# A change to a kernel

A Trainium2 kernel in Tile for eight cores. Each change is traced through the code before it is run; then its result is given, and at the end why.

## The inputs

From the reference program:

~~~python
kernel_name = 'mk_adaln_ffn_d2_seqx_r8_6ee376'
~~~

The reference program's inputs, by name, type and shape, before any split over the cores:

~~~text
x: bfloat16 [32, 128, 128]
fside_BxS_0: bfloat16 [32, 128]
cond_1024: bfloat16 [32, 128]
L0_cond_coeffs: bfloat16 [3, 3, 3]
L0_ffn_Wg: bfloat16 [128, 8]
L0_ffn_bg: bfloat16 [8]
L0_ffn_W1: bfloat16 [8, 128, 256]
L0_ffn_b1: bfloat16 [8, 256]
L0_ffn_W2: bfloat16 [8, 256, 128]
L0_ffn_b2: bfloat16 [8, 128]
L1_cond_Wx: bfloat16 [128, 128]
L1_cond_Wh: bfloat16 [128, 128]
L1_cond_b: bfloat16 [128]
L1_ffn_ln_scale: bfloat16 [128]
L1_ffn_ln_bias: bfloat16 [128]
L1_ffn_gate_w: bfloat16 [8, 128]
L1_ffn_Wg: bfloat16 [8, 128, 256]
L1_ffn_Wu: bfloat16 [8, 128, 256]
L1_ffn_Wd: bfloat16 [8, 256, 128]
L1_ffn_sWg: bfloat16 [128, 256]
L1_ffn_sWu: bfloat16 [128, 256]
L1_ffn_sWd: bfloat16 [256, 128]
~~~

## The kernel

This version passes the check below. Parts that the changes do not touch are left out, as marked.

~~~python
import numpy as np
import ml_dtypes
from concourse import bass, mybir
F32 = mybir.dt.float32
BF = mybir.dt.bfloat16
FP16 = mybir.dt.float16
AF = mybir.ActivationFunctionType
OP = mybir.AluOpType
AX = mybir.AxisListType
E = 8
D = 128
NB = 32
W = 2 * NB
SWEEPS = 5
TOL = 2.0 ** -9
POOL_I = ((), (4, 6))
def input_shard_spec():
    b = ("core_a", "core_b", "hbm")
    return {
        "x": (b, None, None),
        "fside_BxS_0": (b, None),
        "cond_1024": (b, None),
    }
def _bc(ap, n):
    return ap.unsqueeze(len(ap.shape)).to_broadcast(list(ap.shape) + [n])
def _top2_gates(nc, pool, pre, lg, inv_t, eps, gt, w):
    v = nc.vector
    t3 = lambda n: pool.tile([128, 2, E], F32, name=pre + n)
    t2 = lambda n: pool.tile([128, 2], F32, name=pre + n)
    z, s2, rd = t2("z"), t2("s2"), t2("rd")
    mx, d, th, sel, den, ex, es = (t3(n) for n in "mx d th sel den ex es".split())
    for r in range(2):
        v.max(out=mx[:, r, :], in_=lg[:, r, :])
    yield
    w.tensor_tensor(d[:], lg, _bc(mx[:, :, 0], E), OP.subtract)
    v.tensor_tensor(sel[:], lg, _bc(mx[:, :, 1], E), OP.is_ge)
    yield
    nc.scalar.activation(th[:], d[:], AF.Tanh, scale=0.5 * inv_t)
    yield
    w.tensor_scalar(den[:], th[:], -1.0, 1.0, OP.mult, OP.add)
    yield
    v.reciprocal(den[:], den[:])
    w.tensor_scalar(ex[:], th[:], 1.0, None, OP.add)
    yield
    w.tensor_tensor(ex[:], ex[:], den[:], OP.mult)
    yield
    w.tensor_tensor(es[:], ex[:], sel[:], OP.mult)
    yield
    v.tensor_reduce(z[:], ex[:], AX.X, OP.add)
    v.tensor_reduce(s2[:], es[:], AX.X, OP.add)
    yield
    v.scalar_tensor_tensor(rd[:], z[:], float(eps), s2[:], OP.mult, OP.add)
    yield
    v.reciprocal(rd[:], rd[:])
    yield
    w.tensor_tensor(gt, es[:], _bc(rd[:], E), OP.mult)
    yield
def kernel(tc, ins, outs):
    nc = tc.nc
    out = outs[0]
    v, s, pe, g = nc.vector, nc.scalar, nc.tensor, nc.gpsimd
# ... lines 62 to 73 left out
    with tc.sbuf_pool(name="const", bufs=1) as cp, tc.sbuf_pool(name="work", bufs=1) as wp, \
            tc.sbuf_pool(name="rot", bufs=3) as rp, tc.psum_pool(name="ps", bufs=1) as pp:
        def bank(i, shape=(128, 512), dt=F32, name="bk"):
            return pp.tile(list(shape), dt, name=name, tag=f"k{i}", bufs=1)
        s.preload_act_table(AF.Gelu)
        f, c = ins["fside_BxS_0"], ins["cond_1024"]
        FC = [cp.tile([36, 128], BF, name=f"FC{i}") for i in range(2)]
        nc.sync.dma_start(out=FC[1][:], in_=c[:, :].unsqueeze(1).to_broadcast([4, 9, 128]))
        CT = cp.tile([128, 152], BF, name="CT")
        nc.scalar.dma_start(out=CT[:], in_=const_d[:])
        nc.sync.dma_start(out=FC[0][:], in_=f[:, :].unsqueeze(1).to_broadcast([4, 9, 128]))
        I = CT[:, 0:128]
        mk = CT[0:36, 128:152].bitcast(F32)
        cf = cp.tile([36, 3], BF, name="cf")
# ... lines 88 to 90 left out
        X = [cp.tile([128, 2, D], BF, name=f"X{h}") for h in range(2)]
        xv_ = [ins["x"][2 * h:2 * h + 2, :, :].flatten().rearrange("(p r d) -> p r d", p=128, r=2) for h in range(2)]
        Wx = cp.tile([128, 128], BF, name="Wx")
        Wh = cp.tile([128, 128], BF, name="Wh")
        nc.scalar.dma_start(out=X[0][:], in_=xv_[0])
        nc.scalar.dma_start(out=Wx[:], in_=ins["L1_cond_Wx"][:, :])
        dz = cp.tile([128, 512], BF, name="dz")
        v.memset(dz[:], 0.0)
        bpad = cp.tile([128, 128], BF, name="bpad")
        v.memset(bpad[:], 0.0)
        bgp = cp.tile([128, 2, E], BF, name="bgp")
# ... lines 102 to 104 left out
        W1 = cp.tile([128, E, 256], BF, name="W1")
        W2 = cp.tile([128, E, 2, D], BF, name="W2")
        w1v = ins["L0_ffn_W1"][:, :, :].rearrange("e d h -> d e h")
        w2v = ins["L0_ffn_W2"][:, :, :].rearrange("e (p c) d -> p e c d", c=2)
        b1r = cp.tile([8, 256], BF, name="b1r")
        b2r = cp.tile([8, D], BF, name="b2r")
# ... lines 111 to 117 left out
        Wg0 = cp.tile([128, E], BF, name="Wg0")
        nc.gpsimd.dma_start(out=Wg0[:], in_=ins["L0_ffn_Wg"][:, :])
        nc.gpsimd.dma_start(out=bgp[0:1, :, :], in_=ins["L0_ffn_bg"][:].unsqueeze(0).to_broadcast([2, E]).unsqueeze(0))
        hc4 = cp.tile([4, 128], BF, name="hc4")
        nc.gpsimd.dma_start(out=hc4[:], in_=c[:, :])
        gw = cp.tile([128, 8], BF, name="gw")
        ln = cp.tile([128, 2], BF, name="ln")
# ... lines 125 to 128 left out
        Wg = cp.tile([128, 9, 256], BF, name="Wg")
        Wu = cp.tile([128, 9, 256], BF, name="Wu")
        Wd = cp.tile([128, 9, 2, D], BF, name="Wd")
# ... lines 132 to 137 left out
        e0 = cp.tile([128, 128], BF, name="e0")
        v.memset(e0[:], 0.0)
        v.memset(e0[0:1, :], 1.0)
        ones16 = cp.tile([128, 256], BF, name="ones16")
        v.memset(ones16[:], 1.0)
        one1 = cp.tile([128, 1], FP16, name="one1")
        v.memset(one1[:], 1.0 / 128)
        epst = cp.tile([128, 1], F32, name="epst")
        v.memset(epst[:], 1e-5)
        Cm = cp.tile([128, 128], BF, name="Cm")
        g.tensor_scalar(Cm[:], I, 1.0 / 128, None, OP.subtract)
        mh = cp.tile([128, 2], F32, name="mh")
        g.memset(mh[:], -0.5)
        m128 = cp.tile([128, 128], F32, name="m128")
        g.memset(m128[:], 1.0 / 128)
        F36 = cp.tile([36, 3, 128], BF, name="F36")
        G36 = cp.tile([36, 2, 256], BF, name="G36")
        b1T = cp.tile([128, 2, 8], F32, name="b1T")
        h0T = cp.tile([128, 4], FP16, name="h0T")
# ... lines 157 to 159 left out
        for h, z in enumerate((a, b)):
            z.h = h
            z.xT = cp.tile([128, 256], BF, name=f"xT{h}")
            z.dW = cp.tile([128, 256], BF, name=f"dW{h}")
            z.gt0 = cp.tile([128, 2, E], F32, name=f"gtA{h}")
            z.gt1 = cp.tile([128, 2, E], F32, name=f"gtB{h}")
            z.yT = cp.tile([128, 256], BF, name=f"yT{h}")
            z.xp = cp.tile([128, 256], FP16, name=f"xp{h}")
            z.H = cp.tile([128, 256], FP16, name=f"H{h}")
            z.ends = [cp.tile([128, 2, NB + 1], FP16, name=f"end{h}{i}") for i in range(2)]
            z.mine = cp.tile([128, 2, D], BF, name=f"mine{h}")
            z.yp, z.u, z.hh, z.oe, z.pr = None, {}, {}, {}, {}
        y1 = [wp.tile([36, 128], BF, name=f"y1{i}") for i in range(2)]
        y2 = [wp.tile([36, 128], BF, name=f"y2{i}") for i in range(2)]
        def warm(n, k=0, cols=512):
            wz = bank(k, name="wz")
            for _ in range(n):
                pe.matmul(wz[:, 0:cols], dz[:, 0:128], dz[:, 0:cols], start=True, stop=True)
        def powers():
            s.activation(y1[0][:], FC[0][:], AF.Identity, scale=mk[:, 0:1], bias=mk[:, 1:2])
            s.activation(y2[0][:], FC[0][:], AF.Identity, scale=mk[:, 2:3], bias=mk[:, 3:4])
            v.tensor_scalar(y1[1][:], FC[1][:], mk[:, 4:5], mk[:, 5:6], OP.mult, OP.add)
            v.tensor_scalar(y2[1][:], FC[1][:], mk[:, 6:7], mk[:, 7:8], OP.mult, OP.add)
            gtab(0)
            gtab(1)
            for i in (2, 1, 0):
                v.scalar_tensor_tensor(F36[:, i, :], y1[0][:], cf[:, i:i + 1], y2[0][:], OP.mult, OP.mult)
        def gtab(n):
            gv = G36[:, n // 2].rearrange("p (c n q) -> p n c q", c=2, n=2)[:, n % 2]
            v.scalar_tensor_tensor(gv, y1[1][:].rearrange("p (q c) -> p c q", c=2), mk[:, 8 + n:9 + n],
                                   y2[1][:].rearrange("p (q c) -> p c q", c=2), OP.mult, OP.mult)
        def transp(z):
            wps = bank((1, 4)[z.h], (128, 256), BF, name="wps")
            for r in range(2):
                pe.transpose(wps[:, r * 128:(r + 1) * 128], X[z.h][:, r, :], I)
            s.copy(z.xT[:], wps[:])
        def cond(z):
# ... lines 197 to 202 left out
            ta = wp.tile([128, 256], F32, name=f"ta{h}")
# ... lines 204 to 211 left out
        def router0(z):
# ... lines 213 to 216 left out
            for r in range(2):
                pe.matmul(lp[:, r, :], z.dW[:, r * 128:(r + 1) * 128], Wg0[:], start=False, stop=r == 1,
                          skip_group_check=True)
            lg = wp.tile([128, 2, E], F32, name=f"lg{h}")
            v.tensor_copy(lg[:], lp[:])
            yield
            yield from _top2_gates(nc, wp, f"a{h}", lg[:], 1.0 / 5.0, 1e-9, z.gt0[:], (v, g)[z.h])
            z.gb = wp.tile([128, 2, E], BF, name=f"gb0{h}")
            (v, g)[z.h].tensor_copy(z.gb[:], z.gt0[:])
            yield
        def gates_t(z):
            gTp = bank((6, 7)[z.h], (8, 256), name="gTp")
            for r in range(2):
                pe.matmul(gTp[:, r * 128:(r + 1) * 128], z.gb[:, r, :], I, start=True, stop=True)
            z.gT = wp.tile([8, 256], BF, name=f"gT{z.h}")
            v.tensor_copy(z.gT[:], gTp[:])
        def up0(z, e):
            z.u[e] = bank(e % 2, (128, 2, 256), name="u")
            z.hh[e] = rp.tile([128, 2, 256], BF, name="h0", tag="h0", bufs=5)
            for cc in range(2):
                pe.matmul(z.u[e][:, cc, :], W1[:, e, cc::2], z.dW[:], start=True, stop=True)
        def gelu0(z, e, cc):
            s.activation(z.hh[e][:, cc, :], z.u[e][:, cc, :], AF.Gelu, bias=b1T[:, cc, e:e + 1])
        def down0(z, e):
            if e >= 6:
                z.oe[e] = bank(((3, 4), (2, 3))[z.h][e - 6], (128, 2, D), name="oe")
                dst = z.oe[e]
            else:
                if e % 2 == 0:
                    z.oe[e] = bank(((3, 4, 2), (2, 3, 4))[z.h][e // 2], (128, 2, 2, D), name="oe")
                dst = z.oe[e - e % 2][:, e % 2]
            hh = z.hh.pop(e)
            for r in range(2):
                for cc in range(2):
                    pe.matmul(dst[:, r, :], hh[:, cc, r * 128:(r + 1) * 128], W2[:, e, cc, :],
                              start=cc == 0, stop=cc == 1)
        def prod0(z, e):
            n = 1 if e >= 6 else 2
            z.pr[e] = rp.tile([128, n, 2, D], BF, name="pr", tag="pr")
            gv_ = z.gt0[:, :, e:e + n].rearrange("p r e -> p e r")
            src = z.oe.pop(e)[:]
            v.tensor_tensor(z.pr[e][:], src.unsqueeze(1) if n == 1 else src, _bc(gv_, D), OP.mult)
        def accum0(z, e):
            if z.yp is None:
                z.yp = bank(7, (128, 256), name="yp")
            pr = z.pr.pop(e)
            for k in range(1 if e >= 6 else 2):
                for r in range(2):
                    pe.matmul(z.yp[:, r * 128:(r + 1) * 128], pr[:, k, r, :], I, start=e + k + r == 0, stop=False,
                              skip_group_check=True)
        def experts0(z):
            up0(z, 0)
            yield
            for e in range(E):
                gelu0(z, e, 0)
                if e + 1 < E:
                    up0(z, e + 1)
                else:
                    up0(b, 0)
                if e == 6:
# ... lines 277 to 283 left out
                gelu0(z, e, 1)
                z.u.pop(e)
                if 0 < e < 7:
                    down0(z, e - 1)
# ... lines 288 to 293 left out
        def tail0(z):
            accum0(z, 4)
            yield
            pe.matmul(z.yp[:], b2r[:], z.gT[:], start=False, stop=False, skip_group_check=True)
            accum0(z, 6)
            yield
# ... lines 300 to 304 left out
            for ch in range(2):
                pe.matmul(z.ps[:, 2 * ch:2 * ch + 2], Wx[:], yv[:, ch], start=False, stop=False, skip_group_check=True)
                yield
            xp = bank(6 if z.h == 0 else 1, (128, 256), name="xp")
            pe.matmul(xp[:], Wx[:], z.xT[:], start=True, stop=False)
            pe.matmul(xp[:], bpad[:], ones16[:], start=False, stop=False)
            pe.matmul(xp[:], Wx[:], z.yT[:], start=False, stop=True)
            v.tensor_scalar(z.xp[:], xp[:], 60000.0, -60000.0, OP.min, OP.max)
            yield
        def classes(ap):
            return ap.rearrange("p (c n q ch) -> p ch c n q", c=2, n=2, ch=2)
        def sweep_bank(z, stop, k):
            ps = bank(k, (128, 8, 2, NB), name="step")
            xv = classes(z.xT[:])
            for ch in range(2):
                pe.matmul(ps[:, 2 * ch:2 * ch + 2], Wx[:], xv[:, ch], start=ch == 0, stop=False, skip_group_check=True)
            pe.matmul(ps[:, 0:4], bpad[:], ones16[:], start=False, stop=stop, skip_group_check=True)
            return ps
        def cls(ap, k):
            return ap.rearrange("p (c n q ch) -> p c ch n q", c=2, n=2, ch=2)[:, k % 2, k // 2]
        def steps(z, ps, prev, last, end, mid=None):
            for k in range(4):
                if prev is not None:
                    pe.matmul(ps[:, k], Wh[:], prev, start=False, stop=True, skip_group_check=True)
                if last:
                    dst = cls(z.H[:], k)
                elif k == 3:
                    dst = end[:, :, 1:1 + NB]
                else:
                    st = rp.tile([128, 2, NB], FP16, name="st", tag=f"st{z.h}")
                    dst = st[:]
                if k == 3 and mid:
                    mid()
                s.activation(dst, ps[:, k], AF.Tanh)
                prev = dst
                yield
        def guess(z):
            yield from steps(z, sweep_bank(z, True, 2 + z.h), None, False, z.ends[1])
        def fill(z, ps):
            xv = classes(z.xp[:])
            for ch in range(2):
                pe.matmul(ps[:, 2 * ch:2 * ch + 2], I, xv[:, ch], start=ch == 0, stop=False, skip_group_check=True)
        def rnn(z):
            for w in range(SWEEPS):
                h0, h1 = (slice(4 * q, 4 * q + 4) for q in (w % 2, 1 - w % 2))
                yield from steps(z, z.ps[:, h0], z.ends[(w + 1) % 2][:, :, 0:NB], w == SWEEPS - 1, z.ends[w % 2],
                                 (lambda: fill(z, z.ps[:, h1])) if w < SWEEPS - 1 else None)
        def verify(zs):
            d = wp.tile([128, 2, 2, NB - 1], F32, name="vd")
            cn = wp.tile([128, 2], F32, name="vc")
            for z in zs:
                v.tensor_tensor(d[:, z.h], cls(z.H[:], 3)[:, :, 0:NB - 1], z.ends[SWEEPS % 2][:, :, 1:NB], OP.subtract)
                v.tensor_reduce(cn[:, z.h:z.h + 1], d[:, z.h].rearrange("p n q -> p (n q)"), AX.X, OP.max,
                                apply_absolute_value=True)
                v.tensor_scalar(cn[:, z.h:z.h + 1], cn[:, z.h:z.h + 1], TOL, None, OP.is_le)
                yield
            vp = b.rl[0:1, 300:301]
            for z in zs:
                pe.matmul(vp, cn[:, z.h:z.h + 1], m128[:, 0:1], start=False, stop=z.h == 1, skip_group_check=True)
            bad = wp.tile([1, 1], mybir.dt.int32, name="bad")
            v.tensor_scalar(bad[:], vp, 2.0, None, OP.is_lt)
            a.flag = nc.values_load(bad[:], skip_runtime_bounds_check_because="only compared with 0")
            yield
        def redo(zs, k):
            wg, wu = (t[:].rearrange("p e (j c) -> p c e j", c=2) for t in (Wg, Wu))
            flat = lambda ap: ap.rearrange("p a j -> p (a j)")
            with tc.If(a.flag != 0):
                for z in zs:
                    st = z.ends[SWEEPS % 2]
                    with tc.For_i(0, NB, 1):
                        ps = bank(k, (128, 8, 2, NB), name="step")
                        fill(z, ps)
                        prev = st[:, :, 0:NB]
                        for q in range(4):
                            pe.matmul(ps[:, q], Wh[:], prev, start=False, stop=True, skip_group_check=True)
                            prev = cls(z.H[:], q)
                            s.activation(prev, ps[:, q], AF.Tanh)
                        v.tensor_copy(st[:, :, 1:1 + NB], prev)
                    fgt = wp.tile([128, 2, 9], F32, name=f"fw{z.h}")
                    drain(router1(z, k, v, fgt[:, :, 0:E], "f"))
                    v.memset(fgt[:, :, E:E + 1], 1.0 - z.h)
                    sa = wp.tile([128, 2, D], F32, name=f"fa{z.h}")
                    yb = bank(k, (128, 2, D), name="fy")
                    for r in range(2):
                        pe.matmul(yb[:, r, :], z.yT[:, r * 128:(r + 1) * 128], I, start=True, stop=True)
                    v.tensor_copy(sa[:], yb[:])
                    fg = wp.tile([128, 2, 256], BF, name=f"fg{z.h}")
                    ft = wp.tile([128, 2, 256], BF, name=f"ft{z.h}")
                    with tc.For_i(0, 9, 1) as e:
                        gp = bank(k, (128, 2, 256), name="fgp")
                        for cc in range(2):
                            pe.matmul(gp[:, cc, :], flat(wg[:, cc, bass.ds(e, 1), :]), z.H[:], start=True, stop=True)
                        s.activation(fg[:], gp[:], AF.Silu)
                        up = bank(k, (128, 2, 256), name="fup")
                        for cc in range(2):
                            pe.matmul(up[:, cc, :], flat(wu[:, cc, bass.ds(e, 1), :]), z.H[:], start=True, stop=True)
                        v.tensor_tensor(ft[:], fg[:], up[:], OP.mult)
                        po = bank(k, (128, 2, D), name="fo")
                        for r in range(2):
                            for cc in range(2):
                                pe.matmul(po[:, r, :], ft[:, cc, r * 128:(r + 1) * 128],
                                          flat(Wd[:, bass.ds(e, 1), cc, :]), start=cc == 0, stop=cc == 1)
                        for r in range(2):
                            v.scalar_tensor_tensor(sa[:, r, :], po[:, r, :], fgt[:, r, bass.ds(e, 1)], sa[:, r, :],
                                                   OP.mult, OP.add)
                    if z.h == 0:
                        v.tensor_tensor(z.mine[:], sa[:], X[0][:], OP.add)
                        continue
                    hi, lo = fix[:, 0], fix[:, 1]
                    sv = sa[:].rearrange("p r d -> p (r d)")
                    v.tensor_copy(hi, sv)
                    v.tensor_tensor(lo, sv, hi, OP.subtract)
                    v.memset(z.yT[:], 0.0)
                    v.memset(Wd[:, 0:E], 0.0)
        def consts1():
            gs = cp.tile([128, 8], F32, name="gs")
            g.tensor_tensor(gs[:], gw[:], ln[:, 0:1].to_broadcast([128, 8]), OP.mult)
            gp = cp.tile([128, 2, 8], BF, name="gsp")
            g.tensor_copy(gp[:, 0], gs[:])
            g.tensor_tensor(gp[:, 1], gs[:], gp[:, 0], OP.subtract)
            lnb = cp.tile([128, 128], BF, name="lnb")
# ... lines 426 to 429 left out
            pe.matmul(cps[:, 0], Cm[:], gp[:, 1], start=False, stop=True, skip_group_check=True)
            pe.matmul(cps[:, 1], lnb[:], gw[:], start=False, stop=True, skip_group_check=True)
            yield
            v.tensor_copy(Rt[:, 0:8], cps[:, 0])
            v.tensor_tensor(Rt[:, 8:16], cps[:, 0], Rt[:, 0:8], OP.subtract)
            v.tensor_copy(cb[:], cps[:, 1])
            yield
        fix = cp.tile([128, 2, 256], BF, name="fix")
        g.memset(fix[:], 0.0)
        Rt = cp.tile([128, 16], BF, name="Rt")
        cb = cp.tile([128, 8], F32, name="cb")
        def router1(z, k, w, gt, pre=""):
            h = f"{pre}{z.h}"
            bk = z.rl = bank(k, name="rl")
            hc, rl = bk[:, 0:256], bk[:, 256:274].rearrange("p (r x) -> p r x", r=2)
            pe.matmul(hc, Cm[:], z.H[:], start=True, stop=True, skip_group_check=True)
            yield
            sq = wp.tile([128, 256], FP16, name=f"sq{h}")
            s.activation(sq[:], hc, AF.Square)
            yield
            for r in range(2):
                cs = slice(r * 128, (r + 1) * 128)
                pe.matmul(rl[:, r, 0:8], z.H[:, cs], Rt[:, 0:8], start=False, stop=False, skip_group_check=True)
                pe.matmul(rl[:, r, 0:8], z.H[:, cs], Rt[:, 8:16], start=False, stop=True, skip_group_check=True)
            for r in range(2):
                pe.matmul(rl[:, r, 8:9], sq[:, r * 128:(r + 1) * 128], one1[:], start=False, stop=True,
                          skip_group_check=True)
            yield
            var = wp.tile([128, 2], F32, name=f"var{h}")
            s.activation(var[:], rl[:, :, 8], AF.Identity, bias=epst[:])
            yield
            g.tensor_tensor(var[:], var[:], mh[:], OP.pow)
            yield
            lg = wp.tile([128, 2, E], F32, name=f"lgb{h}")
            for r in range(2):
                v.scalar_tensor_tensor(lg[:, r, :], rl[:, r, 0:8], var[:, r:r + 1], cb[:], OP.mult, OP.add)
            yield
            yield from _top2_gates(nc, wp, f"b{h}", lg[:], 1.0, 1e-5, gt, w)
        class L1:
            def __init__(self, z):
                self.z, h = z, z.h
                self.order = ([8] + list(range(8)), list(range(8)) + [8])[h]
                self.gb, self.ub = ((0, 2), (2, 0))[h], ((1, 3), (3, 1))[h]
                self.gp, self.up, self.sg, self.t, self.oe = {}, {}, {}, {}, {}
                z.pend, z.acc = {}, None
            def G(self, i):
                p = self.gp[i] = bank(self.gb[i % 2], (128, 2, 256), name="gp")
                for cc in range(2):
                    pe.matmul(p[:, cc, :], Wg[:, self.order[i], cc::2], self.z.H[:], start=True, stop=True)
            def U(self, i):
                p = self.up[i] = bank(self.ub[i % 2], (128, 2, 256), name="up")
                for cc in range(2):
                    pe.matmul(p[:, cc, :], Wu[:, self.order[i], cc::2], self.z.H[:], start=True, stop=True)
            def S(self, i):
                self.sg[i] = rp.tile([128, 2, 256], BF, name="sg", tag="sg")
                s.activation(self.sg[i][:], self.gp.pop(i)[:], AF.Silu)
            def T(self, i):
                t = self.t[i] = rp.tile([128, 2, 256], BF, name="t1", tag="t1", bufs=4)
                if i in POOL_I[self.z.h]:
                    us = rp.tile([128, 2, 256], BF, name="us", tag="us")
                    s.copy(us[:], self.up.pop(i)[:])
                    g.tensor_tensor(t[:], self.sg.pop(i)[:], us[:], OP.mult)
                else:
                    v.tensor_tensor(t[:], self.sg.pop(i)[:], self.up.pop(i)[:], OP.mult)
            def acc(self):
                z = self.z
                z.acc = bank(7, (128, 2, D), name="acc")
                for r in range(2):
                    pe.matmul(z.acc[:, r, :], z.yT[:, r * 128:(r + 1) * 128], I, start=r == 0, stop=False,
                              skip_group_check=True)
                for q in range(2 * z.h):
                    pe.matmul(z.acc[:].rearrange("p r d -> p (r d)"), I, fix[:, q], start=False, stop=False,
                              skip_group_check=True)
            def D(self, i):
                e, t = self.order[i], self.t.pop(i)
                if e < 8 and e % 2 == 0:
                    self.oe[e // 2] = bank(4 + e // 2 % 2, (128, 2, 2, D), name="oe1")
                for r in range(2):
                    for cc in range(2):
                        dst = self.z.acc[:, r, :] if e == 8 else self.oe[e // 2][:, e % 2, r, :]
                        pe.matmul(dst, t[:, cc, r * 128:(r + 1) * 128], Wd[:, e, cc, :], start=e < 8 and cc == 0,
                                  stop=e < 8 and cc == 1, skip_group_check=e == 8)
            def P(self, k):
                p = self.z.pend[k] = rp.tile([128, 2, 2, D], BF, name="pr1", tag="pr")
                gv_ = self.z.gt1[:, :, 2 * k:2 * k + 2].rearrange("p r e -> p e r")
                v.tensor_tensor(p[:], self.oe.pop(k)[:], _bc(gv_, D), OP.mult)
            def A(self, k):
                p = self.z.pend.pop(k)
                for q in range(2):
                    pe.matmul(self.z.acc[:].rearrange("p r d -> p (r d)"), I, p[:, q].rearrange("p r d -> p (r d)"),
                              start=False, stop=k == 3 and q == 1, skip_group_check=True)
            def fin(self):
                v.tensor_tensor(self.z.mine[:], self.z.acc[:], X[self.z.h][:], OP.add)
        def ship(z):
            h = z.h
            every = cp.tile([128, 8, 256], BF, name=f"every{h}")
            with tc.collective(replica_groups=[list(range(8))], shared_outs=[every[:]], sems=1) as cc_:
                (recv,) = cc_.sems
                cc_.remote_dma_broadcast_einops(every[:], z.mine[:].rearrange("p r d -> p (r d)"), remote_sem=recv,
                                                repeat="R p f -> S p R f")
                cc_.wait_inc(recv, 16, acquire=[every[:]])
            ov = out[:, :, :].rearrange("(R h n) t d -> h R (n t d)", R=8, h=2)[h].rearrange("R (p f) -> p R f", p=128)
            nc.sync.dma_start(out=ov, in_=every[:])
        def step(gen, n=1):
            ok = True
            for _ in range(n):
                ok = next(gen, 0) is None
            return ok
        def drain(*gens):
            gens = list(gens)
            while gens:
                gens = [q for q in gens if step(q)]
        ET = mybir.EngineType
        with tc.manual_schedule(engines={ET.PE, ET.Activation, ET.DVE}):
            warm(8)
            powers()
            transp(a)
            ca, cb_, ga, gb = cond(a), cond(b), guess(a), guess(b)
            step(ca)
            step(ga)
# ... lines 550 to 553 left out
            step(ga)
            step(gb)
            step(ca)
            b1p = bank(1, (128, 2, 8), name="b1p")
# ... lines 558 to 612 left out
            def gl(e):
                gelu0(b, e, 0)
                gelu0(b, e, 1)
                b.u.pop(e)
# ... lines 617 to 636 left out
            work = {
                (4, 0): (lambda: down0(b, 2), lambda: drain(rtb), lambda: step(cs, 2)),
                (4, 1): (lambda: up0(b, 5),),
                (5, 0): (lambda: down0(b, 3), lambda: prod0(b, 0)),
                (5, 1): (lambda: up0(b, 6), lambda: gates_t(b)),
                (6, 0): (lambda: down0(b, 4), lambda: prod0(b, 2)),
                (6, 1): (lambda: up0(b, 7), lambda: accum0(b, 0)),
                (7, 0): (lambda: down0(b, 5), lambda: prod0(b, 4)),
                (7, 1): (lambda: down0(b, 6), lambda: prod0(b, 6)),
            }
            for e, cc in work:
                gelu0(b, e, cc)
                step(ra)
                for w in work[e, cc]:
                    w()
            s.preload_act_table(AF.Silu)
# ... lines 653 to 655 left out
            step(ra)
            b.ps = sweep_bank(b, False, 6)
            step(tb, 3)
            step(ra)
            step(tb)
            step(rb)
            step(ra)
            step(tb)
            step(rb)
            step(ra)
            step(tb)
            while step(ra):
                step(rb)
                warm(1, 4, 256)
            vf, ra_, rb_ = verify((a, b)), router1(a, 7, g, a.gt1[:]), router1(b, 6, g, b.gt1[:])
            la, lb = L1(a), L1(b)
            step(ra_)
            la.G(0)
            step(ra_)
            step(rb)
            la.U(0)
            step(ra_, 2)
            la.S(0)
            step(rb)
            la.G(1)
            step(ra_)
            for n in range(18):
                i, odd = divmod(n, 2)
                if n:
                    step(rb)
                if odd:
                    la.T(i)
                    if i < 8:
                        la.U(i + 1)
                elif n:
                    la.S(i)
                    if i < 8:
                        la.G(i + 1)
                    la.D(i - 1)
                else:
                    la.acc()
                if n in (9, 13, 17):
                    la.P(n // 4 - 2)
                if n in (12, 16):
                    la.A(n // 4 - 3)
                if 0 < n:
                    step(ra_, 2)
            drain(rb)
            step(rb_)
            la.D(8)
            la.P(3)
            lb.G(0)
            lb.U(0)
            la.A(2)
            step(vf, 2)
            step(rb_)
            step(vf)
            step(rb_)
            la.A(3)
            la.fin()
            redo((a, b), 0)
            ship(a)
            lb.acc()
            for i in range(9):
                lb.S(i)
                if i < 8:
                    lb.G(i + 1)
                if i:
                    lb.D(i - 1)
                step(rb_, 3)
                lb.T(i)
                if i < 8:
                    lb.U(i + 1)
                if i == 3:
                    drain(rb_)
                    lb.P(0)
                if i in (4, 6, 8):
                    lb.P(i // 2 - 1)
                if i in (4, 6, 8):
                    lb.A(i // 2 - 2)
            lb.D(8)
            lb.A(3)
            lb.fin()
            ship(b)
~~~

## The check

Each version is built for the chip and then run in the instruction-level simulator with its race detector on. The run must end, and the outputs must be finite and agree with the reference within bounds. A version can fail by a data race, a semaphore race, a deadlock, NaN or inf, wrong values, a read of memory that it has not written, or a refusal by the build. The simulator fills memory that was never written with NaN and refuses most reads of bytes that still belong to an earlier tile. Tile gives a tile its slot at its first write; tiles of one tag take their slots in the order in which the code first writes them, while other ready work may be reordered; a deadlock over slots is found when the kernel is built.

## Change 1, to the kernel above

~~~diff
--- before.py
+++ after.py
@@ -13,7 +13,7 @@
 W = 2 * NB
 SWEEPS = 5
 TOL = 2.0 ** -9
-POOL_I = ((), (4, 6))
+POOL_I = ((4, 6), (3, 5, 7))
 def input_shard_spec():
     b = ("core_a", "core_b", "hbm")
     return {
@@ -23,7 +23,7 @@
     }
 def _bc(ap, n):
     return ap.unsqueeze(len(ap.shape)).to_broadcast(list(ap.shape) + [n])
-def _top2_gates(nc, pool, pre, lg, inv_t, eps, gt, w):
+def _top2_gates(nc, pool, pre, lg, inv_t, eps, gt, w, fine=False):
     v = nc.vector
     t3 = lambda n: pool.tile([128, 2, E], F32, name=pre + n)
     t2 = lambda n: pool.tile([128, 2], F32, name=pre + n)
@@ -33,6 +33,8 @@
         v.max(out=mx[:, r, :], in_=lg[:, r, :])
     yield
     w.tensor_tensor(d[:], lg, _bc(mx[:, :, 0], E), OP.subtract)
+    if fine:
+        yield
     v.tensor_tensor(sel[:], lg, _bc(mx[:, :, 1], E), OP.is_ge)
     yield
     nc.scalar.activation(th[:], d[:], AF.Tanh, scale=0.5 * inv_t)
@@ -40,6 +42,8 @@
     w.tensor_scalar(den[:], th[:], -1.0, 1.0, OP.mult, OP.add)
     yield
     v.reciprocal(den[:], den[:])
+    if fine:
+        yield
     w.tensor_scalar(ex[:], th[:], 1.0, None, OP.add)
     yield
     w.tensor_tensor(ex[:], ex[:], den[:], OP.mult)
@@ -55,6 +59,58 @@
     yield
     w.tensor_tensor(gt, es[:], _bc(rd[:], E), OP.mult)
     yield
+class Plan:
+    ENGINES = ("PE", "ACT", "DVE", "Pool")
+    LAT = 180
+    OWN = {"PE": 0, "ACT": 60, "DVE": 120, "Pool": 100}
+    HOLD = {"PE": 100, "ACT": 200, "DVE": 0, "Pool": 0}
+    def __init__(self):
+        self.tasks = {}
+    def add(self, name, engine, dur, deps, prio, fn, *args):
+        self.tasks[name] = (engine, dur, [d for d in deps if d and d != name], prio, fn, args)
+    def run(self, done):
+        ts = self.tasks
+        known = lambda d: d in ts
+        deps = {n: [d for d in t[2] if known(d)] for n, t in ts.items()}
+        end, free, left = {}, dict.fromkeys(self.ENGINES, 0), dict(ts)
+        def lat(d, n):
+            return self.OWN.get(ts[d][0], 0) if ts[d][0] == ts[n][0] else self.LAT
+        def est(n, memo):
+            if n not in memo:
+                en = ts[n][0]
+                t = max(free.values()) if en == "ALL" else free[en]
+                if en == "ALL":
+                    t = 0
+                for d in deps[n]:
+                    e = end[d] if d in end else est(d, memo) + ts[d][1]
+                    t = max(t, e + lat(d, n))
+                memo[n] = t
+            return memo[n]
+        while left:
+            memo = {}
+            ready = [n for n in left if all(d in end for d in deps[n])]
+            urgent = [n for n in left if ts[n][3] == 0 and ts[n][0] in self.ENGINES]
+            ok = []
+            for n in ready:
+                en, dur, _, prio = ts[n][:4]
+                t = est(n, memo)
+                if prio and en in self.HOLD and any(
+                        ts[u][0] == en and t + dur > est(u, memo) + self.HOLD[en] and est(u, memo) >= t - 1 and
+                        est(u, memo) < t + dur for u in urgent):
+                    continue
+                ok.append((t, prio, n))
+            ok = ok or [(est(n, memo), ts[n][3], n) for n in ready]
+            t0 = min(ok)[0]
+            en = ts[min(ok)[2]][0]
+            t, prio, n = min((o for o in ok if ts[o[2]][0] == en and o[0] <= t0 + 40), key=lambda o: (o[1], o[0]))
+            fn, args = left.pop(n)[4:]
+            end[n] = t + ts[n][1]
+            if en == "ALL":
+                for q in free:
+                    free[q] = max(free[q], t) + ts[n][1]
+            else:
+                free[en] = end[n]
+            fn(*args)
 def kernel(tc, ins, outs):
     nc = tc.nc
     out = outs[0]
@@ -252,7 +308,7 @@
                               start=cc == 0, stop=cc == 1)
         def prod0(z, e):
             n = 1 if e >= 6 else 2
-            z.pr[e] = rp.tile([128, n, 2, D], BF, name="pr", tag="pr")
+            z.pr[e] = rp.tile([128, n, 2, D], BF, name="pr", tag="pr", bufs=6)
             gv_ = z.gt0[:, :, e:e + n].rearrange("p r e -> p e r")
             src = z.oe.pop(e)[:]
             v.tensor_tensor(z.pr[e][:], src.unsqueeze(1) if n == 1 else src, _bc(gv_, D), OP.mult)
@@ -322,48 +378,63 @@
             return ps
         def cls(ap, k):
             return ap.rearrange("p (c n q ch) -> p c ch n q", c=2, n=2, ch=2)[:, k % 2, k // 2]
-        def steps(z, ps, prev, last, end, mid=None):
+        def guess(z):
+            ps = sweep_bank(z, True, 2 + z.h)
+            prev = None
             for k in range(4):
-                if prev is not None:
+                if k:
                     pe.matmul(ps[:, k], Wh[:], prev, start=False, stop=True, skip_group_check=True)
-                if last:
-                    dst = cls(z.H[:], k)
-                elif k == 3:
-                    dst = end[:, :, 1:1 + NB]
-                else:
-                    st = rp.tile([128, 2, NB], FP16, name="st", tag=f"st{z.h}")
-                    dst = st[:]
-                if k == 3 and mid:
-                    mid()
-                s.activation(dst, ps[:, k], AF.Tanh)
-                prev = dst
+                prev = z.ends[1][:, :, 1:1 + NB]
+                if k < 3:
+                    prev = rp.tile([128, 2, NB], FP16, name="st", tag=f"st{z.h}")[:]
+                s.activation(prev, ps[:, k], AF.Tanh)
                 yield
-        def guess(z):
-            yield from steps(z, sweep_bank(z, True, 2 + z.h), None, False, z.ends[1])
         def fill(z, ps):
             xv = classes(z.xp[:])
             for ch in range(2):
                 pe.matmul(ps[:, 2 * ch:2 * ch + 2], I, xv[:, ch], start=ch == 0, stop=False, skip_group_check=True)
+        def rmm(z, n):
+            w, k = divmod(n, 4)
+            prev = z.prev if k else z.ends[(w + 1) % 2][:, :, 0:NB]
+            pe.matmul(z.ps[:, 4 * (w % 2) + k], Wh[:], prev, start=False, stop=True, skip_group_check=True)
+        def rfill(z, w):
+            fill(z, z.ps[:, 4 - 4 * (w % 2):8 - 4 * (w % 2)])
+        def rtanh(z, n):
+            w, k = divmod(n, 4)
+            if w == SWEEPS - 1:
+                z.prev = cls(z.H[:], k)
+            elif k == 3:
+                z.prev = z.ends[w % 2][:, :, 1:1 + NB]
+            else:
+                z.prev = rp.tile([128, 2, NB], FP16, name="st", tag=f"st{z.h}")[:]
+            s.activation(z.prev, z.ps[:, 4 * (w % 2) + k], AF.Tanh)
         def rnn(z):
-            for w in range(SWEEPS):
-                h0, h1 = (slice(4 * q, 4 * q + 4) for q in (w % 2, 1 - w % 2))
-                yield from steps(z, z.ps[:, h0], z.ends[(w + 1) % 2][:, :, 0:NB], w == SWEEPS - 1, z.ends[w % 2],
-                                 (lambda: fill(z, z.ps[:, h1])) if w < SWEEPS - 1 else None)
-        def verify(zs):
-            d = wp.tile([128, 2, 2, NB - 1], F32, name="vd")
-            cn = wp.tile([128, 2], F32, name="vc")
-            for z in zs:
-                v.tensor_tensor(d[:, z.h], cls(z.H[:], 3)[:, :, 0:NB - 1], z.ends[SWEEPS % 2][:, :, 1:NB], OP.subtract)
-                v.tensor_reduce(cn[:, z.h:z.h + 1], d[:, z.h].rearrange("p n q -> p (n q)"), AX.X, OP.max,
-                                apply_absolute_value=True)
-                v.tensor_scalar(cn[:, z.h:z.h + 1], cn[:, z.h:z.h + 1], TOL, None, OP.is_le)
+            for n in range(4 * SWEEPS):
+                z.n = n + 1
+                rmm(z, n)
+                if n % 4 == 3 and n // 4 < SWEEPS - 1:
+                    rfill(z, n // 4)
+                rtanh(z, n)
                 yield
+        def verify(z):
+            d = wp.tile([128, 2, NB - 1], F32, name=f"vd{z.h}")
+            v.tensor_tensor(d[:], cls(z.H[:], 3)[:, :, 0:NB - 1], z.ends[SWEEPS % 2][:, :, 1:NB], OP.subtract)
+            yield
+            z.cn = wp.tile([128, 1], F32, name=f"vc{z.h}")
+            v.tensor_reduce(z.cn[:], d[:].rearrange("p n q -> p (n q)"), AX.X, OP.max, apply_absolute_value=True)
+            yield
+            v.tensor_scalar(z.cn[:], z.cn[:], TOL, None, OP.is_le)
+            yield
+        def verdict(zs):
             vp = b.rl[0:1, 300:301]
             for z in zs:
-                pe.matmul(vp, cn[:, z.h:z.h + 1], m128[:, 0:1], start=False, stop=z.h == 1, skip_group_check=True)
+                pe.matmul(vp, z.cn[:], m128[:, 0:1], start=False, stop=z.h == 1, skip_group_check=True)
+            yield
             bad = wp.tile([1, 1], mybir.dt.int32, name="bad")
             v.tensor_scalar(bad[:], vp, 2.0, None, OP.is_lt)
+            yield
             a.flag = nc.values_load(bad[:], skip_runtime_bounds_check_because="only compared with 0")
+            redo(zs, 7)
             yield
         def redo(zs, k):
             wg, wu = (t[:].rearrange("p e (j c) -> p c e j", c=2) for t in (Wg, Wu))
@@ -464,33 +535,32 @@
             for r in range(2):
                 v.scalar_tensor_tensor(lg[:, r, :], rl[:, r, 0:8], var[:, r:r + 1], cb[:], OP.mult, OP.add)
             yield
-            yield from _top2_gates(nc, wp, f"b{h}", lg[:], 1.0, 1e-5, gt, w)
+            yield from _top2_gates(nc, wp, f"b{h}", lg[:], 1.0, 1e-5, gt, w, pre == "")
         class L1:
             def __init__(self, z):
                 self.z, h = z, z.h
                 self.order = ([8] + list(range(8)), list(range(8)) + [8])[h]
                 self.gb, self.ub = ((0, 2), (2, 0))[h], ((1, 3), (3, 1))[h]
-                self.gp, self.up, self.sg, self.t, self.oe = {}, {}, {}, {}, {}
+                self.gp, self.up, self.us, self.sg, self.t, self.oe = {}, {}, {}, {}, {}, {}
                 z.pend, z.acc = {}, None
-            def G(self, i):
-                p = self.gp[i] = bank(self.gb[i % 2], (128, 2, 256), name="gp")
-                for cc in range(2):
-                    pe.matmul(p[:, cc, :], Wg[:, self.order[i], cc::2], self.z.H[:], start=True, stop=True)
-            def U(self, i):
-                p = self.up[i] = bank(self.ub[i % 2], (128, 2, 256), name="up")
-                for cc in range(2):
-                    pe.matmul(p[:, cc, :], Wu[:, self.order[i], cc::2], self.z.H[:], start=True, stop=True)
+            def G(self, i, cc):
+                if not cc:
+                    self.gp[i] = bank(self.gb[i % 2], (128, 2, 256), name="gp")
+                pe.matmul(self.gp[i][:, cc, :], Wg[:, self.order[i], cc::2], self.z.H[:], start=True, stop=True)
+            def U(self, i, cc):
+                if not cc:
+                    self.up[i] = bank(self.ub[i % 2], (128, 2, 256), name="up")
+                pe.matmul(self.up[i][:, cc, :], Wu[:, self.order[i], cc::2], self.z.H[:], start=True, stop=True)
             def S(self, i):
-                self.sg[i] = rp.tile([128, 2, 256], BF, name="sg", tag="sg")
+                self.sg[i] = rp.tile([128, 2, 256], BF, name="sg", tag="sg", bufs=8)
                 s.activation(self.sg[i][:], self.gp.pop(i)[:], AF.Silu)
+            def C(self, i):
+                self.us[i] = rp.tile([128, 2, 256], BF, name="us", tag="us", bufs=4)
+                s.copy(self.us[i][:], self.up.pop(i)[:])
             def T(self, i):
-                t = self.t[i] = rp.tile([128, 2, 256], BF, name="t1", tag="t1", bufs=4)
-                if i in POOL_I[self.z.h]:
-                    us = rp.tile([128, 2, 256], BF, name="us", tag="us")
-                    s.copy(us[:], self.up.pop(i)[:])
-                    g.tensor_tensor(t[:], self.sg.pop(i)[:], us[:], OP.mult)
-                else:
-                    v.tensor_tensor(t[:], self.sg.pop(i)[:], self.up.pop(i)[:], OP.mult)
+                t = self.t[i] = rp.tile([128, 2, 256], BF, name="t1", tag="t1", bufs=8)
+                e, up = (g, self.us) if i in POOL_I[self.z.h] else (v, self.up)
+                e.tensor_tensor(t[:], self.sg.pop(i)[:], up.pop(i)[:], OP.mult)
             def acc(self):
                 z = self.z
                 z.acc = bank(7, (128, 2, D), name="acc")
@@ -500,24 +570,22 @@
                 for q in range(2 * z.h):
                     pe.matmul(z.acc[:].rearrange("p r d -> p (r d)"), I, fix[:, q], start=False, stop=False,
                               skip_group_check=True)
-            def D(self, i):
-                e, t = self.order[i], self.t.pop(i)
-                if e < 8 and e % 2 == 0:
+            def D(self, i, r):
+                e, t = self.order[i], self.t[i]
+                if e < 8 and e % 2 == 0 and r == 0:
                     self.oe[e // 2] = bank(4 + e // 2 % 2, (128, 2, 2, D), name="oe1")
-                for r in range(2):
-                    for cc in range(2):
-                        dst = self.z.acc[:, r, :] if e == 8 else self.oe[e // 2][:, e % 2, r, :]
-                        pe.matmul(dst, t[:, cc, r * 128:(r + 1) * 128], Wd[:, e, cc, :], start=e < 8 and cc == 0,
-                                  stop=e < 8 and cc == 1, skip_group_check=e == 8)
+                for cc in range(2):
+                    dst = self.z.acc[:, r, :] if e == 8 else self.oe[e // 2][:, e % 2, r, :]
+                    pe.matmul(dst, t[:, cc, r * 128:(r + 1) * 128], Wd[:, e, cc, :], start=e < 8 and cc == 0,
+                              stop=e < 8 and cc == 1, skip_group_check=e == 8)
             def P(self, k):
-                p = self.z.pend[k] = rp.tile([128, 2, 2, D], BF, name="pr1", tag="pr")
+                p = self.z.pend[k] = rp.tile([128, 2, 2, D], BF, name="pr1", tag="pr", bufs=6)
                 gv_ = self.z.gt1[:, :, 2 * k:2 * k + 2].rearrange("p r e -> p e r")
                 v.tensor_tensor(p[:], self.oe.pop(k)[:], _bc(gv_, D), OP.mult)
-            def A(self, k):
-                p = self.z.pend.pop(k)
-                for q in range(2):
-                    pe.matmul(self.z.acc[:].rearrange("p r d -> p (r d)"), I, p[:, q].rearrange("p r d -> p (r d)"),
-                              start=False, stop=k == 3 and q == 1, skip_group_check=True)
+            def A(self, k, q):
+                p = self.z.pend[k]
+                pe.matmul(self.z.acc[:].rearrange("p r d -> p (r d)"), I, p[:, q].rearrange("p r d -> p (r d)"),
+                          start=False, stop=k == 3 and q == 1, skip_group_check=True)
             def fin(self):
                 v.tensor_tensor(self.z.mine[:], self.z.acc[:], X[self.z.h][:], OP.add)
         def ship(z):
@@ -667,73 +735,65 @@
             while step(ra):
                 step(rb)
                 warm(1, 4, 256)
-            vf, ra_, rb_ = verify((a, b)), router1(a, 7, g, a.gt1[:]), router1(b, 6, g, b.gt1[:])
-            la, lb = L1(a), L1(b)
-            step(ra_)
-            la.G(0)
-            step(ra_)
-            step(rb)
-            la.U(0)
-            step(ra_, 2)
-            la.S(0)
-            step(rb)
-            la.G(1)
-            step(ra_)
-            for n in range(18):
-                i, odd = divmod(n, 2)
-                if n:
-                    step(rb)
-                if odd:
-                    la.T(i)
-                    if i < 8:
-                        la.U(i + 1)
-                elif n:
-                    la.S(i)
-                    if i < 8:
-                        la.G(i + 1)
-                    la.D(i - 1)
-                else:
-                    la.acc()
-                if n in (9, 13, 17):
-                    la.P(n // 4 - 2)
-                if n in (12, 16):
-                    la.A(n // 4 - 3)
-                if 0 < n:
-                    step(ra_, 2)
-            drain(rb)
-            step(rb_)
-            la.D(8)
-            la.P(3)
-            lb.G(0)
-            lb.U(0)
-            la.A(2)
-            step(vf, 2)
-            step(rb_)
-            step(vf)
-            step(rb_)
-            la.A(3)
-            la.fin()
-            redo((a, b), 0)
-            ship(a)
-            lb.acc()
-            for i in range(9):
-                lb.S(i)
-                if i < 8:
-                    lb.G(i + 1)
-                if i:
-                    lb.D(i - 1)
-                step(rb_, 3)
-                lb.T(i)
-                if i < 8:
-                    lb.U(i + 1)
-                if i == 3:
-                    drain(rb_)
-                    lb.P(0)
-                if i in (4, 6, 8):
-                    lb.P(i // 2 - 1)
-                if i in (4, 6, 8):
-                    lb.A(i // 2 - 2)
-            lb.D(8)
-            lb.A(3)
-            lb.fin()
+            plan = Plan()
+            add = plan.add
+            last = 4 * SWEEPS - 1
+            for n in range(b.n, last + 1):
+                w, k = divmod(n, 4)
+                add(f"rm{n}", "PE", 33, [f"rt{n - 1}", f"rf{w - 1}"], 0, rmm, b, n)
+                if k == 3 and w < SWEEPS - 1:
+                    add(f"rf{w}", "PE", 132, [f"rm{n}"], 1, rfill, b, w)
+                add(f"rt{n}", "ACT", 104, [f"rm{n}"], 0, rtanh, b, n)
+            for z, nm in ((a, "a"), (b, "b")):
+                gen = router1(z, (5, 6)[z.h], g, z.gt1[:])
+                chain = [("PE", 131), ("ACT", 264), ("PE", 30), ("ACT", 146), ("Pool", 664), ("DVE", 276), ("DVE", 154),
+                         ("Pool", 167), ("DVE", 85), ("ACT", 107), ("Pool", 163), ("DVE", 169), ("Pool", 212),
+                         ("Pool", 176), ("Pool", 176), ("DVE", 170), ("DVE", 71), ("DVE", 81), ("Pool", 169)]
+                prev = f"rt{last}" if z.h else ""
+                for q, (en, dur) in enumerate(chain):
+                    add(f"q{nm}{q}", en, dur, [prev], 10 if z.h else 20, next, gen, None)
+                    prev = f"q{nm}{q}"
+                gen = verify(z)
+                prev = f"rt{last}" if z.h else ""
+                for q, dur in enumerate((133, 133, 69)):
+                    add(f"v{nm}{q}", "DVE", dur, [prev], 5 if z.h else 60, next, gen, None)
+                    prev = f"v{nm}{q}"
+                L = L1(z)
+                sh = L.order.index(8)
+                post = ["if"] if z.h else []
+                for i in range(9):
+                    pr = 100 * (1 + z.h) + 10 * i
+                    e = L.order[i]
+                    pool = i in POOL_I[z.h]
+                    war = (lambda t, j: f"{t}{nm}{j}" if j >= 0 else f"{t}a{9 + j}" if z.h else "")
+                    rd = (lambda j: war("C" if (j in POOL_I[z.h] if j >= 0 else 9 + j in POOL_I[0]) else "T", j))
+                    pg = post if e == 8 else []
+                    h = [f"rt{last}"] if z.h else []
+                    for cc in range(2):
+                        add(f"G{nm}{i}.{cc}", "PE", 131, h + pg + [war("S", i - 2), f"G{nm}{i}.0"], pr - 20, L.G, i, cc)
+                        add(f"U{nm}{i}.{cc}", "PE", 131, h + pg + [rd(i - 2), f"U{nm}{i}.0"], pr - 15, L.U, i, cc)
+                    add(f"S{nm}{i}", "ACT", 478, [f"G{nm}{i}.1", f"T{nm}{i - 8}"], pr, L.S, i)
+                    if pool:
+                        add(f"C{nm}{i}", "ACT", 478, [f"U{nm}{i}.1"], pr + 1, L.C, i)
+                    add(f"T{nm}{i}", "Pool" if pool else "DVE", 1107 if pool else 602,
+                        [f"S{nm}{i}", f"U{nm}{i}.1", f"C{nm}{i}", f"D{nm}{i - 8}.1"], pr, L.T, i)
+                    for r in range(2):
+                        dep = [f"T{nm}{i}", f"acc{nm}", f"D{nm}{i}.0", f"D{nm}{i - 1}.1"] + post
+                        if e < 8 and e % 2 == 0:
+                            k = e // 2
+                            dep += [f"P{nm}{k - 2}" if k >= 2 else f"Pa{k + 2}" if z.h else "qa5" if k == 1 else ""]
+                        add(f"D{nm}{i}.{r}", "PE", 131, dep, pr + 2, L.D, i, r)
+                    if e < 8 and e % 2:
+                        k = e // 2
+                        add(f"P{nm}{k}", "DVE", 602, [f"D{nm}{i}.1", f"q{nm}{len(chain) - 1}"], pr + 3, L.P, k)
+                        for q in range(2):
+                            add(f"A{nm}{k}.{q}", "PE", 131, [f"P{nm}{k}", f"A{nm}{k}.0", f"acc{nm}"], pr + 30, L.A, k, q)
+                add(f"acc{nm}", "PE", 131 + 262 * z.h, post + (["fina"] if z.h else []), 250 if z.h else 90, L.acc)
+                add(f"fin{nm}", "DVE", 335, [f"A{nm}{k}.1" for k in range(4)] + [f"D{nm}{sh}.1"], 0, L.fin)
+            gen = verdict((a, b))
+            add("w0", "PE", 100, ["va2", "vb2", "qb2"], 5, next, gen, None)
+            add("w1", "DVE", 65, ["w0"], 5, next, gen, None)
+            add("if", "ALL", 700, ["w1", "fina"], 0, next, gen, None)
+            add("ship", "Pool", 300, ["if"], 0, ship, a)
+            plan.run(f"rt{b.n - 1}")
             ship(b)
~~~

### Trace

1. Hunks in order.
- `POOL_I` becomes `((4, 6), (3, 5, 7))`, so Pool takes two T products of a and three of b.
- `_top2_gates` gains `fine`, which only adds two yields.
- `Plan` is new: a Python list scheduler that fixes emission order.
- Tag `pr` goes to 6 slots, in `prod0` and in `P`.
- `steps` is split into `guess`, `rmm`, `rfill`, `rtanh`, with new state `z.n` and `z.prev`.
- `verify` is per half, with tiles `vd{h}`, `vc{h}`. `verdict` writes `b.rl[0:1, 300:301]` and calls `redo(zs, 7)`, which moves the fallback from bank 0 to bank 7.
- `L1` has G, U, D, A split into single calls and a new `C`. Tags: `sg` 8 slots, `us` 4, `t1` 8.
- a's router moves from bank 7 to bank 5. The hand-written order becomes `plan.run`.

2. Does the plan match the generators? `router1` yields after hc, sq, rl, var, pow and lg: six steps. With `fine`, the gates yield after max, d, sel, tanh, den, reciprocal, ex, product, es, the two reductions, rd, reciprocal and gt: thirteen. `chain` has 19 entries, and entries 4, 7, 10, 12, 13, 14 and 18 are Pool, matching the `g` lines. `P` depends on `q..18`, the gt write. `verify` has three yields for `va0..2`. `verdict` has three for w0, w1, "if".

3. Does a task touch a Python name before it exists? S pops `gp` after `G.1`; C and T pop `up` or `us` after `U.1` and `C`; T follows S. D reads `t` after T. P pops `oe` after the odd expert's `D.1`, and D is chained through `D{i-1}.1`. A follows P. `z.cn` is set at v1, and w0 waits for va2 and vb2. `b.rl` is set at qb0, and w0 waits for qb2. `b.n` is set by the printed `step(rb)` calls. Unknown names are dropped by `known`, self-dependencies by `d != name`. No dependency cycle appears: b depends on a, and a's tasks up to `fina` never on b.

4. Is the recurrence the same? For sweep w=0, n=3: `rmm` writes half 0, column 3, then `rfill` fills `4:8`. Middle, n=12: `rm12` waits for `rt11` and `rf2`, reads `ends[0][0:NB]` and writes column 4. Last, n=19: w=4, destination `cls(z.H, 3)`, no fill. `fill` has `start=ch == 0`, which clears written bits across the whole 2 KiB bank (the Trainium skill, PSUM page). Could that hit an unfinished half? `rf{w}` waits for `rm{4w+3}`, the current half's final accumulate, and the next half's first accumulate waits for `rf{w}`. Closed.

5. Banks for G and U. a uses 0/2 and 1/3. `G(i)` waits for `S(i-2)`; `U(i)` for `C` or `T` of i-2, so Ua6 waits for Ca4, the real reader on the Pool path. Then Gb0 in bank 2 waits for Sa7 (bank 2), Gb1 in bank 0 for Sa8, Ub0 in bank 3 for Ta7, Ub1 in bank 1 for Ta8; 7 and 8 are not in `POOL_I[0]`. Right on all four.

6. Bank 5: a.rl is last read by the lg step, qa5. Expert pair k=1 of a goes to `4 + 1` = bank 5, and its D waits for "qa5". Later pairs wait for P k-2; b's k=0, 1 wait for Pa2, Pa3. Where a.ps lives is in omitted lines, but `while step(ra)` has exhausted its users. Bank 6: b.rl starts after rt19, the final read of b.ps. Bank 7: acca, then fina, then "if" with redo in 7, then accb, which waits for "if".

7. The verdict column: hc's `start=True` in qb0 clears bank 6. qb2 sets only columns 256 to 273, so the first vp matmul overwrites column 300 and the second adds. No later start hits bank 6 outside the fallback. Closed.

8. Can slots deadlock? Manual order covers PE, ACT and DVE; a slot wait is fatal if the freeing reader sits behind the waiter. The worst place is the If, which is one unit. Before it, b's experts 0..7 may run G, U, S, T, but every Db waits for "if". Those are Tb0..Tb7: eight `t1` tiles. G and U of b's expert 8 carry `pg = post`, so a ninth cannot precede it. Eight slots suffice once all Da are done, and "if" waits for fina, which requires all A and therefore all a's routed D. Exactly enough.

9. Could Tb_j on DVE, waiting for Da(j+1), sit ahead of the Pa that Da needs? Da5 needs Pa0 and Da7 needs Pa1; both need qa18. Tb0 to Tb3 need only Da1 to Da4, free of P. Tb4 ahead of Pa0 would need qa18 later than Tb4 in plan time. The a chain sums to about 3.5 µs of work plus 18 hand-offs at up to 180 ns, near 6.5 µs before contention. Gb0 needs rt19 and Sa7, then four more b experts must follow, each 478 ns on ACT with copies between. Pa0 therefore falls earlier by a wide estimate, though no dependency enforces it.

10. Other tags. Sb_j takes a freed slot, likely that of seq j+1, freed by Ta(j+1), whose ACT producers precede Gb1 through Sa8. `us` has five tiles on four slots; the fifth, Cb7, needs one of the four freed, likely by Ta4. Pb tiles come after "if", when all of a's A are done. Closed.

11. Pool T for a: `sg` and `us` are SBUF and so is `t`. `C` moves PSUM to SBUF on ACT, so the rule that GpSimd cannot touch PSUM (the Trainium skill, PSUM page) holds. Rounding `up` to BF is what b's Pool products also do. Growth is 5+4+1+3 = 13 KiB per partition; the visible weights and tiles are far from the limit.

12. Accumulation in bank 7: every A and the shared D wait for `acc`, the only start there. D's calls for one r complete both cc inside one call, so no start splits an open group. Db8 could follow the `stop` of A(3), but with `skip_group_check=True` on both that stop has no observable effect here, and P3 delays A3 by 602 ns after Db7.

13. The fallback: redo rewrites H, Wd, yT and fix. b's D and acc come after it, as does its shared G and U; a.mine is rewritten before `ship`. All cores build one identical order, so ship(a) precedes ship(b) everywhere.

14. Weighing: no certain fault emerges. The riskiest new access is b's T products reusing `t1` slots ahead of the If. It is closed by `bufs=8` with `pg = post if e == 8` and "if" waiting on "fina"; the residual risk is a slot deadlock from step 9's timing order. The forecast is a pass.

Verdict before the run: it passes the check (chance of passing: 80 in 100).

### Result

The version passed the check.

## Why change 1 passed

A near version deadlocked:

~~~text
concourse.bass_interp.DeadlockException: Deadlock detected!
Tile step_1110 (needed by I-1097, BassTileConditionalBlock from kernel.py::442) is waiting for a slot of tag 'k0' of pool 'ps' (bufs=1); all of that tag's slots are held by gp_1081.
If the tiles on a line above must be live at the same time, raise bufs= for their tag or give some of them another tag.
Core 0, ins I-1306, InstTensorTensor from kernel.py::563 deadlocked waiting for instruction I-1097, BassTileConditionalBlock from kernel.py::442 to start in instruction I-1306
[cut]
~~~

From that version to this one:

~~~diff
--- before.py
+++ after.py
@@ -435,5 +435,5 @@
             yield
             a.flag = nc.values_load(bad[:], skip_runtime_bounds_check_because="only compared with 0")
-            redo(zs, 0)
+            redo(zs, 7)
             yield
         def redo(zs, k):
~~~

The risk is the slot that `redo` takes inside the If. Every PSUM tile of the fallback goes through `bank(k, ...)`, one slot per bank. ACT, DVE and PE run in written order, so a tile that holds that slot when the If begins must not have its reader written behind the If.

The plan lets b's `G` run before "if": only b's shared expert carries `pg = post`. For b, `self.gb` is `(2, 0)`, so every odd `i` puts its `gp` in bank 0. All of a's `gp` tiles are finished by then, because "if" waits for "fina", which waits for all of a's `A` and its shared `D`. The near message shows the clash: `step_1110` inside conditional block I-1097 waits for tag 'k0', held by `gp_1081`. Since a's are all read before the If, that is a b `gp`, and its `S` is written after the If; an `S` written ahead of it would have released the slot.

`redo(zs, 7)` avoids it. Bank 7's holder, a's `acc`, is read by `fin` before the If (`["w1", "fina"]`), and b's `acc` waits through `post`. No planned task holds bank 7 across the If.

The kernel before the change could use bank 0: of b's expert work only `lb.G(0)` and `lb.U(0)` preceded `redo((a, b), 0)`, in banks 2 and 3. The deciding rule, a slot wait that blocks its own release, comes from the code and the message.

On a chip. No chip run of this version is shown, and a pass in the simulator leaves that open.

The trace in hindsight. The forecast was right. Step 6 decided it, with "then "if" with redo in 7, then accb". It did not ask why bank 0 would fail, and step 14 ranked `t1` reuse above it; the near version had the same `t1` slots and stopped on 'k0'.

Step 10 is false in "whose ACT producers precede Gb1 through Sa8": `Sa8` depends on `Ga8.1` and `Ta0` only, so nothing there orders `Ca4` or `Ca6`, which feed `Ta4` and `Ta6`. Only priorities and estimated times place those copies early enough.

Step 9 rested on a timing estimate; the build settles that this emitted order has no slot deadlock. Step 6 left a.ps's bank to left-out lines. The pass does not show whether the fallback arm ran.

To carry over. When a list scheduler may write work ahead of a conditional block under manual order, check for each PSUM tag used inside the block that no earlier tile of it has its reader written after the block, and that the block's listed dependencies guarantee this.
